# A change to a kernel

A Trainium2 kernel in raw Bass. Each change is traced through the code before it is run; then its result is given, and at the end why.

## The inputs

From the reference program:

~~~python
kernel_name = 'mk_seq_preln_d1_jaxref_r8_bb622b'
_drawn_inputs = setup_inputs
def setup_inputs(seed: int=0):
    np.random.seed(seed)
    _w = jnp.asarray
    def _L0_attn_setup():
        import jax, jax.numpy as jnp
        import numpy as np
        B, S, D, H = (4, 256, 128, 16)
        HD = D // H
        LN_EPS = 1e-05
        KERN_EPS = 1e-06
        def kernel_func(q, k):
            scores = jnp.einsum('bhqd,bhkd->bhqk', q, k) / jnp.sqrt(jnp.asarray(HD, q.dtype))
            w = jax.nn.relu(scores)
            return w / (jnp.sum(w, axis=-1, keepdims=True) + KERN_EPS)
        key = jax.random.key(seed)
        k1, k2, k3 = jax.random.split(key, 3)
        scale = 1.0 / np.sqrt(D)
        return {'x': jax.random.normal(k1, (B, S, D), dtype=jnp.float32), 'w_qkv': jax.random.normal(k2, (D, 3 * D), dtype=jnp.float32) * scale, 'w_out': jax.random.normal(k3, (D, D), dtype=jnp.float32) * scale, 'b_out': jnp.zeros((D,), dtype=jnp.float32), 'gamma': jnp.ones((D,), dtype=jnp.float32), 'beta': jnp.zeros((D,), dtype=jnp.float32)}
    _L0_attn_in = _L0_attn_setup()
    def _L0_ffn_setup():
        import jax, jax.numpy as jnp
        import numpy as np
        INPUT_SIZE = 128
        OUTPUT_SIZE = 128
        key = jax.random.key(seed)
        kx, kt, kp, ktn, kpn = jax.random.split(key, 5)
        x = jax.random.normal(kx, (8, 256, INPUT_SIZE), dtype=jnp.float32)
        theta = jax.random.normal(kt, (INPUT_SIZE, OUTPUT_SIZE), dtype=jnp.float32) * 0.02
        phi = jax.random.normal(kp, (INPUT_SIZE, OUTPUT_SIZE), dtype=jnp.float32) * 0.02
        theta_noise = jax.random.normal(ktn, (INPUT_SIZE, OUTPUT_SIZE), dtype=jnp.float32) * 0.01
        phi_noise = jax.random.normal(kpn, (INPUT_SIZE, OUTPUT_SIZE), dtype=jnp.float32) * 0.01
        return {'x': x, 'theta': theta, 'phi': phi, 'theta_noise': theta_noise, 'phi_noise': phi_noise}
    _L0_ffn_in = _L0_ffn_setup()
    _d = {'L0_attn_x': _L0_attn_in['x'], 'L0_attn_w_qkv': _L0_attn_in['w_qkv'], 'L0_attn_w_out': _L0_attn_in['w_out'], 'L0_attn_b_out': _L0_attn_in['b_out'], 'L0_attn_gamma': _L0_attn_in['gamma'], 'L0_attn_beta': _L0_attn_in['beta'], 'L0_ffn_theta': _L0_ffn_in['theta'], 'L0_ffn_phi': _L0_ffn_in['phi'], 'L0_ffn_theta_noise': _L0_ffn_in['theta_noise'], 'L0_ffn_phi_noise': _L0_ffn_in['phi_noise']}
    _x0 = _d['L0_attn_x']
    _d['L0_attn_x'] = jax.random.normal(jax.random.fold_in(jax.random.key(seed), 1), (1, 2048, 128), dtype=_x0.dtype)
    del _x0
    return _d
def setup_inputs(seed=0):
    import zlib
    import numpy as np
    out = dict(_drawn_inputs(seed))
    spreads = {'L0_attn_b_out': (0.0, 0.1), 'L0_attn_gamma': (1.0, 0.2), 'L0_attn_beta': (0.0, 0.1)}
    factors = {'L0_ffn_theta': 8.0, 'L0_ffn_theta_noise': 8.0}
    for name, (base, spread) in spreads.items():
        noise = np.random.default_rng([zlib.crc32(name.encode()), seed]).standard_normal(out[name].shape)
        drawn = base * np.exp(spread * noise) if base else spread * noise
        out[name] = jnp.asarray(drawn.astype(out[name].dtype))
    for name, factor in factors.items():
        out[name] = (out[name] * factor).astype(out[name].dtype)
    return out
~~~

## The kernel

This version passes the check below. Parts that the changes do not touch are left out, as marked.

~~~python
import math
from contextlib import ExitStack
import concourse.bass as bass
from concourse import mybir
F32 = mybir.dt.float32
F32R = mybir.dt.float32r
ALU = mybir.AluOpType
ACT = mybir.ActivationFunctionType
P = 128
S, D, H = 2048, 128, 16
HD = D // H
NT = S // P
TPC = 4
NC = NT // TPC
CW = TPC * P
G = 4
HPG = H // G
VW = 32
STEPS = G * NT
W_STEPS = 4
WARM_UP = 12
PSUM_PAIRS = 3
LN_EPS = 1e-5
DEN_EPS = 1e-6 * math.sqrt(HD)
TWO_PI = 2 * math.pi
ROUND = 1.5 * 2.0**23
TWO_PI_PARTS = (6.28125, 0.0019340515136718750, TWO_PI - 6.28125 - 0.0019340515136718750)
PI_BELOW = 3.1415925
NORM_SEQ = 2
POST_SEQ = 7
class Own:
    def __init__(self, engine, sem, base=0):
        self.engine, self.sem, self.base, self.n = engine, sem, base, 0
# ... lines 34 to 41 left out
def block_kernel(nc, x, w_qkv, w_out, b_out, gamma, beta, theta, phi, theta_noise, phi_noise, out):
# ... lines 43 to 45 left out
    with ctx:
        def sb(name, shape, dt=F32):
            return ctx.enter_context(nc.sbuf_tensor(name, shape, dt))
        def sem(name):
            return ctx.enter_context(nc.semaphore(name))
        ident = sb("ident", [P, P])
        x_sb = sb("x_sb", [P, NT, D])
        xn = sb("xn", [P, NT, D])
        x_beta = sb("x_beta", [P, NT, D])
# ... lines 55 to 60 left out
        beta_b = sb("beta_b", [P, D])
# ... lines 62 to 72 left out
        oT = sb("oT", [P, CW])
        y = sb("y", [P, TPC, D])
        x1 = sb("x1", [P, TPC, D])
        x1n = sb("x1n", [P, TPC, D])
        x1T = sb("x1T", [P, CW])
        sq = sb("sq", [P, TPC, 2, D])
        mag = sb("mag", [P, TPC, D])
        x2 = sb("x2", [P, TPC, D])
        angles = sb("angles", [P, 4, D])
        turns = sb("turns", [P, 2, D])
        ffn_w = sb("ffn_w", [P, 2, D])
        stats = sb("stats", [P, NT, 6])
        mv = sb("mv", [P, NT, 2])
        inv_var = sb("inv_var", [P, NT])
        rstd = sb("rstd", [P, NT])
        stats_p = sb("stats_p", [P, TPC, 6])
        mv_p = sb("mv_p", [P, TPC, 2])
        iv_p = sb("iv_p", [P, 2, TPC])
        spare = sb("spare", [P, 1])
        spare_act = sb("spare_act", [P, 1])
        rs_p = sb("rs_p", [P, 2, TPC])
        sc = [ctx.enter_context(nc.psum_tensor(f"sc{i}", [P, 2, CW], F32)) for i in range(PSUM_PAIRS)]
        pv = [ctx.enter_context(nc.psum_tensor(f"pv{i}", [P, CW], F32)) for i in range(2)]
        xT_bank = [sc[0][:, 0, :], sc[0][:, 1, :], pv[1][:, :], pv[1][:, :]]
# ... lines 97 to 110 left out
        centred = sem("centred")
        xn_ready = sem("xn_ready")
# ... lines 113 to 119 left out
        q_hi_ready = sem("q_hi_ready")
        q_lo_ready = sem("q_lo_ready")
        v_ready = sem("v_ready")
        k0_loaded = [sem(f"k0_loaded{c}") for c in range(NC)]
        k_loaded = [None] + [sem(f"k_loaded{g}") for g in range(1, G)]
        q_first = sem("q_first")
        q_loaded = [sem(f"q_loaded{g}") for g in range(G)]
        xb_ready = sem("xb_ready")
        trig_own = sem("trig_own")
        angles_ready = sem("angles_ready")
        ffn_w_ready = sem("ffn_w_ready")
        scores = [sem("scores_act"), sem("scores_dve")]
        relu = [sem("relu_act"), sem("relu_dve")]
        pv_done = sem("pv_done")
# ... lines 134 to 140 left out
        y_ready = sem("y_ready")
        post_own = [sem("post_own0"), sem("post_own1")]
        iv_ready = [sem("iv_ready0"), sem("iv_ready1")]
        rs_ready = [sem("rs_ready0"), sem("rs_ready1")]
        x1_ready = sem("x1_ready")
        x1n_ready = sem("x1n_ready")
        x1T_done = sem("x1T_done")
        x1T_ready = sem("x1T_ready")
        ffn_done = sem("ffn_done")
        sq_ready = sem("sq_ready")
        sum_ready = sem("sum_ready")
        mag_ready = sem("mag_ready")
        x2_ready = sem("x2_ready")
        stored = sem("stored")
        def chunk(c):
            return bass.ds(c * TPC, TPC)
        class Part:
            def __init__(self, j, half=None):
# ... lines 159 to 161 left out
                self.own = (post_own[half or 0], POST_SEQ * (0 if half else j))
                if half is None:
                    self.o_bank = self.y_bank = pv[1]
                    self.x1_bank = self.ffn_bank = pv[0]
                else:
                    self.pv_bank, self.o_bank = sc[half][:, 0, :], sc[half][:, 1, :]
                    self.y_bank = sc[2][:, half, :]
                    self.x1_bank, self.ffn_bank = self.pv_bank, self.o_bank
            def sl(self):
                return slice(self.lo, self.lo + self.tiles)
            def cols(self):
                return slice(self.lo * P, (self.lo + self.tiles) * P)
            def all(self):
                return range(self.lo, self.lo + self.tiles)
            def rows(self):
                return bass.ds(self.j * TPC + self.lo, self.tiles)
            def pairs(self):
                if self.half is None:
                    return [(2 * self.j, 0), (2 * self.j + 1, 2)]
                return [(2 * self.j + self.half, self.lo)]
        def row(v, d):
            return v[:, :].unsqueeze(1).to_broadcast([P, d, D])
        with nc.Block() as block:
            @block.sync
            def _(sp):
# ... lines 187 to 198 left out
                            src[32 * g:32 * g + 32, lo:lo + n].bitcast(F32),
                        ).then_inc(done, 16)
                def store(part):
                    sp.wait_ge(x2_ready, part.n + 1)
                    sp.dma_start(out_v[:, part.rows(), :], x2[:, part.sl(), :]).then_inc(stored, 16)
                def next_queries(c, g):
                    if isinstance(c, int):
                        sp.wait_ge(q_lo_ready, c + 2)
                    for s in scores:
                        sp.wait_ge(s, STEPS * c + NT * (g + 1))
                    replicate_q(c + 1, g)
                sp.dma_start(x_sb[:, 0:TPC, :], x_v[:, 0:TPC, :]).then_inc(x_loaded[0], 16)
# ... lines 211 to 244 left out
            def _(pool):
# ... lines 246 to 250 left out
                for n in range(3):
                    src = wqkv_sb[:, :].rearrange("p (h c d) -> p c h d", h=H, c=3)[:, n]
                    nc.gpsimd.tensor_copy(w3[:, n, :].rearrange("p (h d) -> p h d", h=H), src).then_inc(w3_ready, 1)
                def pad_v(g):
                    heads = slice(HPG * g, HPG * (g + 1))
                    nc.gpsimd.memset(v_sb[:, :, heads, HD + 1:VW], 0.0).then_inc(v_pad, 1)
                    nc.gpsimd.memset(v_sb[:, :, heads, HD:HD + 1], 1.0).then_inc(v_pad, 1)
                def normalise_x(c):
                    def tiles(v):
                        return v.to_broadcast([P, TPC, D])
                    pool.wait_ge(rstd_ready, c + 1)
                    nc.gpsimd.tensor_tensor(xn[:, chunk(c), :], x_sb[:, chunk(c), :],
                                            tiles(mv[:, chunk(c), 0:1]), ALU.subtract).then_inc(centred, 1)
                    pool.wait_ge(centred, c)
                    nc.gpsimd.tensor_tensor(xn[:, chunk(c), :], xn[:, chunk(c), :],
                                            tiles(rstd[:, chunk(c)].unsqueeze(2)), ALU.mult).then_inc(xn_ready, 1)
                pad_v(0)
                normalise_x(1)
                pool.wait_ge(q_hi_ready, 1)
                for j in (0, 2):
                    pool.dma_start(q_rep[j:P:4, 0, :].bitcast(F32), q_hi[0:32, 0:CW].bitcast(F32)).then_inc(q_first, 16)
                normalise_x(2)
                normalise_x(3)
                for g in range(1, G):
                    pad_v(g)
                pool.wait_ge(consts_loaded, 64)
                pool.wait_ge(xn_ready, NC)
                pool.wait_ge(xT_done, NC)
                for c in range(NC):
                    nc.gpsimd.tensor_tensor(xn[:, chunk(c), :], xn[:, chunk(c), :], row(bout_b, TPC),
                                            ALU.add).then_inc(xb_ready, 1)
                    nc.gpsimd.tensor_tensor(x_beta[:, chunk(c), :], x_sb[:, chunk(c), :], row(beta_b, TPC),
                                            ALU.add).then_inc(xb_ready, 1)
                def finish(part):
                    for n, t in part.pairs():
                        pool.wait_ge(sq_ready, n + 1)
                        nc.gpsimd.tensor_tensor(mag[:, t:t + 2, :], sq[:, t:t + 2, 0, :], sq[:, t:t + 2, 1, :],
                                                ALU.add).then_inc(sum_ready, 1)
                    pool.wait_ge(mag_ready, part.n + 1)
                    nc.gpsimd.tensor_tensor(x2[:, :, :], mag[:, :, :], x1[:, :, :], ALU.add).then_inc(x2_ready, 1)
                finish(Part(0))
                with pool.Fori(1, NC - 1) as c:
                    pool.wait_ge(x2_ready, c)
                    pool.wait_ge(stored, 16 * c)
                    finish(Part(c))
            @block.scalar
            def _(act):
                def root(c):
                    act.wait_ge(var_ready, c + 1)
                    nc.scalar.activation(rstd[:, chunk(c)], inv_var[:, chunk(c)], ACT.Sqrt).then_inc(rstd_ready, 1)
                def take_xT(c):
                    act.wait_ge(xT_done, c + 1)
                    nc.scalar.copy(xT[:, c * CW:(c + 1) * CW], xT_bank[c]).then_inc(xT_ready, 1)
                def take_k(c):
                    act.wait_ge(k_done, c + 1)
                    nc.scalar.copy(k_hi[:, c * CW:(c + 1) * CW], k_bank[c]).then_inc(k_hi_ready, 1)
                def take_q(c):
                    act.wait_ge(q_done, c + 1)
                    nc.scalar.copy(q_hi[:, c * CW:(c + 1) * CW], q_bank[c]).then_inc(q_hi_ready, 1)
# ... lines 310 to 323 left out
                def relu_step(c, s):
                    act.wait_ge(scores[0], STEPS * c + s + 1)
                    nc.scalar.activation(w_buf[:, s % W_STEPS, 0:2, :], sc[2 * s % PSUM_PAIRS][:, :, :],
                                         ACT.Relu).then_inc(relu[0], 1)
                def take_pv(m, bank):
                    act.wait_ge(pv_done, m + 1)
                    if not isinstance(m, int) or m > 0:
                        act.wait_ge(pvT_done, m)
                    nc.scalar.copy(pv_sb[:, :], bank[:, :]).then_inc(pv_out, 1)
                def trig():
                    act.wait_ge(angles_ready, 1)
                    nc.scalar.activation(ffn_w[:, :, :], angles[:, 0:2, :], ACT.Sin).then_inc(ffn_w_ready, 1)
                def sqrt_table():
                    nc.scalar.activation(spare_act[:, :], rstd[:, 0:1], ACT.Sqrt)
                def take_oT(part):
                    act.wait_ge(oT_done, part.n + 1)
                    nc.scalar.copy(oT[:, part.cols()], part.o_bank[:, 0:part.tiles * P]).then_inc(oT_ready, 1)
                def post_root(part, norm):
                    act.wait_ge(iv_ready[norm], part.n + 1)
                    nc.scalar.activation(rs_p[:, norm, part.sl()], iv_p[:, norm, part.sl()],
                                         ACT.Sqrt).then_inc(rs_ready[norm], 1)
                def take_x1T(part):
                    act.wait_ge(x1T_done, part.n + 1)
                    nc.scalar.copy(x1T[:, part.cols()], part.x1_bank[:, 0:part.tiles * P]).then_inc(x1T_ready, 1)
                def square(part, pair):
                    n, t = part.pairs()[pair]
                    act.wait_ge(ffn_done, n + 1)
                    nc.scalar.activation(sq[:, t:t + 2, :, :].rearrange("p t c d -> p (t c d)"),
                                         part.ffn_bank[:, :], ACT.Square).then_inc(sq_ready, 1)
                def magnitude(part):
                    act.wait_ge(sum_ready, part.pairs()[-1][0] + 1)
                    nc.scalar.activation(mag[:, part.sl(), :], mag[:, part.sl(), :], ACT.Sqrt).then_inc(mag_ready, 1)
                def after_pass(j):
                    part = Part(j)
                    return [((0, 6), lambda: take_oT(part)), ((0, 12), lambda: post_root(part, 0)),
                            ((1, 3), lambda: post_root(part, 1)), ((1, 8), lambda: take_x1T(part)),
                            ((1, 10), lambda: square(part, 0)), ((1, 12), lambda: square(part, 1)),
                            ((1, 14), lambda: magnitude(part))]
                def run_pass(c, hooks):
                    for g in range(G):
                        for k in range(NT):
                            relu_step(c, NT * g + k)
                            if k == 1 and not (isinstance(c, int) and c == 0 and g == 0):
                                take_pv(G * c + g - 1, pv[(g + 1) % 2])
                            for at, hook in hooks:
                                if at == (g, k):
                                    hook()
# ... lines 371 to 377 left out
                halves = [Part(NC - 1, 0), Part(NC - 1, 1)]
                act.wait_ge(pv_done, G * NC)
                act.wait_ge(pvT_done, G * NC - 1)
                for part in halves:
                    nc.scalar.copy(pv_sb[:, part.cols()], pv[1][:, part.cols()]).then_inc(pv_out, 1)
                for stage in (take_oT, lambda p: post_root(p, 0), lambda p: post_root(p, 1), take_x1T,
                              lambda p: square(p, 0), magnitude):
                    for part in halves:
                        stage(part)
            @block.vector
            def _(dve):
                own = Own(dve, ln_own)
                def statistics(c):
                    dve.wait_ge(x_loaded[c], 16)
                    for t in range(c * TPC, (c + 1) * TPC):
                        last = nc.vector.bn_stats(stats[:, t, :], x_sb[:, t, :])
# ... lines 394 to 399 left out
                def normalise_x(c):
                    dve.wait_ge(rstd_ready, c + 1)
                    for t in range(c * TPC, (c + 1) * TPC):
                        last = nc.vector.tensor_scalar(xn[:, t, :], x_sb[:, t, :], mv[:, t, 0:1], rstd[:, t:t + 1],
                                                       ALU.subtract, ALU.mult)
                    last.then_inc(xn_ready, 1)
# ... lines 406 to 410 left out
                def take_k(c):
                    low_part(k_lo, k_hi, k_hi_ready, k_lo_ready, c, k_bank[c])
                def take_q(c):
                    low_part(q_lo, q_hi, q_hi_ready, q_lo_ready, c, q_bank[c])
# ... lines 415 to 466 left out
                def post_stats(part, src):
                    for t in part.all():
                        last = nc.vector.bn_stats(stats_p[:, t, :], src[:, t, :])
                    part.chain(last)
                def post_inverse(part, norm):
                    nc.vector.memset(spare[:, :], 0.0)
                    for t in part.all():
                        last = nc.vector.bn_aggr(mv_p[:, t, :], stats_p[:, t, :])
                    part.chain(last)
                    part.chain(nc.vector.tensor_scalar_add(iv_p[:, norm, part.sl()], mv_p[:, part.sl(), 1], LN_EPS))
                    nc.vector.reciprocal(iv_p[:, norm, part.sl()],
                                         iv_p[:, norm, part.sl()]).then_inc(iv_ready[norm], 1)
                def times_gamma(part):
                    for t in part.all():
                        last = nc.vector.scalar_tensor_tensor(out=y[:, t, :], in0=y[:, t, :], scalar=mv_p[:, t, 0:1],
                                                              in1=gamma_b[:, :], op0=ALU.subtract, op1=ALU.mult)
                    part.chain.later(last)
                def first_residual(part):
                    dve.wait_ge(rs_ready[0], part.n + 1)
                    part.chain.wait()
                    for t in part.all():
                        last = nc.vector.scalar_tensor_tensor(
                            out=x1[:, t, :], in0=y[:, t, :], scalar=rs_p[:, 0, t:t + 1],
                            in1=x_beta[:, bass.ds(part.j * TPC + t, 1), :].rearrange("p o d -> p (o d)"),
                            op0=ALU.mult, op1=ALU.add)
                    last.then_inc(x1_ready, 1)
                    dve.wait_ge(x1_ready, part.n + 1)
                def normalise_x1(part):
                    dve.wait_ge(rs_ready[1], part.n + 1)
                    for t in part.all():
                        last = nc.vector.tensor_scalar(x1n[:, t, :], x1[:, t, :], mv_p[:, t, 0:1],
                                                       rs_p[:, 1, t:t + 1], ALU.subtract, ALU.mult)
                    last.then_inc(x1n_ready, 1)
                def start_chain(part):
                    part.chain = Own(dve, *part.own)
                    return part
                def after_pass(j):
                    part = start_chain(Part(j))
                    return [((0, 8), lambda: residual(part)), ((0, 9), lambda: post_stats(part, y)),
                            ((0, 10), lambda: post_inverse(part, 0)), ((0, 11), lambda: times_gamma(part)),
                            ((0, 13), lambda: first_residual(part)), ((0, 14), lambda: post_stats(part, x1)),
                            ((1, 1), lambda: post_inverse(part, 1)), ((1, 5), lambda: normalise_x1(part)),
                            ((3, 0), lambda: dve.wait_ge(x2_ready, part.n + 1))]
                def run_pass(c, hooks):
                    for g in range(G):
                        for k in range(NT):
                            relu_step(c, NT * g + k)
                            if k == 3 and not (isinstance(c, int) and c == 0 and g == 0):
                                normalise(G * c + g - 1, pv[(g + 1) % 2], (g - 1) % G, c=c)
                            for at, hook in hooks:
                                if at == (g, k):
                                    hook()
                own = Own(dve, trig_own)
                run_pass(0, [((0, 4), lambda: take_k(2)), ((0, 6), lambda: take_k(3)),
                             ((1, 8), lambda: take_q(1)), ((2, 8), lambda: take_q(2)),
                             ((3, 8), lambda: take_q(3))]
                         + [((1 + n // 8, 9 + n % 8 if n < 7 else n - 7), part)
                            for n, part in enumerate(trig_angles(own))])
                dve.wait_ge(xb_ready, 2 * NC)
                dve.wait_ge(consts_loaded, 64)
                with dve.Fori(1, NC) as c:
                    run_pass(c, after_pass(c - 1))
                halves = [start_chain(Part(NC - 1, 0)), start_chain(Part(NC - 1, 1))]
                def tail_sum(part):
                    dve.wait_ge(sq_ready, part.pairs()[0][0] + 1)
                    nc.vector.tensor_tensor(mag[:, part.sl(), :], sq[:, part.sl(), 0, :], sq[:, part.sl(), 1, :],
                                            ALU.add).then_inc(sum_ready, 1)
                def tail_finish(part):
                    dve.wait_ge(mag_ready, part.n + 1)
                    nc.vector.tensor_tensor(x2[:, part.sl(), :], mag[:, part.sl(), :], x1[:, part.sl(), :],
                                            ALU.add).then_inc(x2_ready, 1)
                for part in halves:
                    normalise(G * NC - 1 + part.half, part.pv_bank, G - 1, part.sl())
                for stage in (residual, lambda p: post_stats(p, y), lambda p: post_inverse(p, 0), times_gamma,
                              first_residual, lambda p: post_stats(p, x1), lambda p: post_inverse(p, 1),
                              normalise_x1):
                    for part in halves:
                        stage(part)
                dve.wait_ge(x2_ready, NC - 1)
                dve.wait_ge(stored, 16 * (NC - 1))
                for stage in (tail_sum, tail_finish):
                    for part in halves:
                        stage(part)
            @block.tensor
            def _(pe):
                def transpose_x(c):
                    pe.wait_ge(xn_ready, c + 1)
                    if c == 3:
                        pe.wait_ge(xT_ready, 3)
                    for t in range(TPC):
                        last = nc.tensor.transpose(xT_bank[c][:, t * P:(t + 1) * P], xn[:, c * TPC + t, :],
                                                   ident[:, :])
                    last.then_inc(xT_done, 1)
                def project_k(c):
                    if c == 2:
                        pe.wait_ge(xT_ready, 4)
                    elif c == 3:
                        pe.wait_ge(k_hi_ready, 3)
                        pe.wait_ge(k_lo_ready, 3)
                    else:
                        pe.wait_ge(xT_ready, c + 1)
                    nc.tensor.matmul(k_bank[c], w3[:, 1, :], xT[:, c * CW:(c + 1) * CW], start=True,
                                     stop=True).then_inc(k_done, 1)
                def project_q(c):
                    if c > 0:
                        pe.wait_ge(normed, c)
                    nc.tensor.matmul(q_bank[c], w3[:, 0, :], xT[:, c * CW:(c + 1) * CW], start=True,
                                     stop=True).then_inc(q_done, 1)
                def project_v(c):
                    if c == 2:
                        pe.wait_ge(k_hi_ready, 4)
                        pe.wait_ge(k_lo_ready, 4)
                    elif c == 3:
                        pe.wait_ge(v_ready, 3)
                    for t in range(TPC):
                        last = nc.tensor.matmul(v_bank[c][:, t * P:(t + 1) * P],
                                                xT[:, (c * TPC + t) * P:(c * TPC + t + 1) * P], w3[:, 2, :],
                                                start=True, stop=True)
                    last.then_inc(v_done, 1)
# ... lines 586 to 661 left out
                def transpose_tiles(bank, src, tiles, done):
                    for n, t in enumerate(tiles):
                        last = nc.tensor.transpose(bank[:, n * P:(n + 1) * P], src(t), ident[:, :])
                    last.then_inc(done, 1)
# ... lines 666 to 668 left out
                def transpose_o(part):
                    pe.wait_ge(normed, G * part.j + G + (part.half or 0))
                    transpose_tiles(part.o_bank, lambda t: o_sb[:, t, :], part.all(), oT_done)
                def project_out(part):
                    pe.wait_ge(oT_ready, part.n + 1)
                    for n, t in enumerate(part.all()):
                        last = nc.tensor.matmul(part.y_bank[:, n * P:(n + 1) * P], oT[:, t * P:(t + 1) * P],
                                                wout_sb[:, :], start=True, stop=True)
                    last.then_inc(proj_done, 1)
                def transpose_x1(part):
                    pe.wait_ge(x1n_ready, part.n + 1)
                    if part.half is None:
                        pe.wait_ge(normed, G * part.j + G + 1)
                    transpose_tiles(part.x1_bank, lambda t: x1n[:, t, :], part.all(), x1T_done)
                def ffn(part, pair):
                    n, t = part.pairs()[pair]
                    if pair == 0:
                        pe.wait_ge(x1T_ready, part.n + 1)
                    else:
                        pe.wait_ge(sq_ready, n)
                    for i in range(2):
                        last = nc.tensor.matmul(part.ffn_bank[:, i * 2 * D:(i + 1) * 2 * D],
                                                x1T[:, (t + i) * P:(t + i + 1) * P],
                                                ffn_w[:, :, :].rearrange("p c d -> p (c d)"), start=True, stop=True)
                    last.then_inc(ffn_done, 1)
                def after_pass(j):
                    part = Part(j)
                    return [((0, 5), lambda: transpose_o(part)), ((0, 7), lambda: project_out(part)),
                            ((1, 7), lambda: transpose_x1(part)), ((1, 9), lambda: ffn(part, 0)),
                            ((1, 11), lambda: ffn(part, 1))]
                def run_pass(c, hooks):
                    for s in range(STEPS):
                        score_step(c, s)
                        if s == 0:
                            if isinstance(c, int) and c == 0:
                                project_v(1)
                                transpose_x(2)
                            else:
                                value_step(c - 1, STEPS - 1)
                            continue
                        g, k = divmod(s - 1, NT)
                        if k == 2 and not (isinstance(c, int) and c == 0 and g == 0):
                            transpose_pv(G * c + g - 1, pv[(g + 1) % 2])
                        for at, hook in hooks:
                            if at == (g, k):
                                hook()
                        value_step(c, s - 1)
                run_pass(0, [((0, 1), lambda: transpose_x(3)), ((0, 3), lambda: project_k(2)),
                             ((0, 5), lambda: project_k(3)), ((0, 7), lambda: project_v(2)),
                             ((0, 9), lambda: project_v(3))]
                         + [((c, 7), lambda c=c: project_q(c)) for c in range(1, NC)])
                pe.wait_ge(consts_loaded, 64)
                pe.wait_ge(ffn_w_ready, 1)
                with pe.Fori(1, NC) as c:
                    run_pass(c, after_pass(c - 1))
                value_step(NC - 1, STEPS - 1)
                halves = [Part(NC - 1, 0), Part(NC - 1, 1)]
                for part in halves:
                    transpose_pv(G * NC - 1 + part.half, part.pv_bank, part.all())
                for stage in (transpose_o, project_out, transpose_x1, lambda p: ffn(p, 0)):
                    for part in halves:
                        stage(part)
_INS = ["x", "w_qkv", "w_out", "b_out", "gamma", "beta", "theta", "phi", "theta_noise", "phi_noise"]
def kernel(**inputs):
    import numpy as np
    import concourse.bacc as bacc
# ... lines 735 to 737 left out
    for name in _INS:
# ... lines 739 to 741 left out
        args.append(nc.dram_tensor(f"{name}_dram", a.shape, mybir.dt.from_np(a.dtype), kind="ExternalInput").ap())
    args.append(nc.dram_tensor("out_dram", (1, S, D), F32, kind="ExternalOutput").ap())
# ... lines 744 to 747 left out
~~~

## The check

Each version is built for the chip and then run in the instruction-level simulator with its race detector on. The run must end, and the outputs must be finite and agree with the reference within bounds. A version can fail by a data race, a semaphore race, a deadlock, NaN or inf, wrong values, a read of memory that it has not written, or a refusal by the build. The simulator fills memory that was never written with NaN and refuses most reads of bytes that still belong to an earlier tile.

## Change 1, to the kernel above

~~~diff
--- before.py
+++ after.py
@@ -19,6 +19,7 @@
 STEPS = G * NT
 W_STEPS = 4
 WARM_UP = 12
+TAIL_WARM_UP = 20
 PSUM_PAIRS = 3
 LN_EPS = 1e-5
 DEN_EPS = 1e-6 * math.sqrt(HD)
@@ -73,7 +74,6 @@
         oT = sb("oT", [P, CW])
         y = sb("y", [P, TPC, D])
         x1 = sb("x1", [P, TPC, D])
-        x1n = sb("x1n", [P, TPC, D])
         x1T = sb("x1T", [P, CW])
         sq = sb("sq", [P, TPC, 2, D])
         mag = sb("mag", [P, TPC, D])
@@ -81,6 +81,7 @@
         angles = sb("angles", [P, 4, D])
         turns = sb("turns", [P, 2, D])
         ffn_w = sb("ffn_w", [P, 2, D])
+        averager = sb("averager", [P, P])
         stats = sb("stats", [P, NT, 6])
         mv = sb("mv", [P, NT, 2])
         inv_var = sb("inv_var", [P, NT])
@@ -90,7 +91,7 @@
         iv_p = sb("iv_p", [P, 2, TPC])
         spare = sb("spare", [P, 1])
         spare_act = sb("spare_act", [P, 1])
-        rs_p = sb("rs_p", [P, 2, TPC])
+        rs_p = sb("rs_p", [P, TPC])
         sc = [ctx.enter_context(nc.psum_tensor(f"sc{i}", [P, 2, CW], F32)) for i in range(PSUM_PAIRS)]
         pv = [ctx.enter_context(nc.psum_tensor(f"pv{i}", [P, CW], F32)) for i in range(2)]
         xT_bank = [sc[0][:, 0, :], sc[0][:, 1, :], pv[1][:, :], pv[1][:, :]]
@@ -124,9 +125,13 @@
         k_loaded = [None] + [sem(f"k_loaded{g}") for g in range(1, G)]
         q_first = sem("q_first")
         q_loaded = [sem(f"q_loaded{g}") for g in range(G)]
+        x_centred = sem("x_centred")
         xb_ready = sem("xb_ready")
         trig_own = sem("trig_own")
         angles_ready = sem("angles_ready")
+        averager_ready = sem("averager_ready")
+        trig_done = sem("trig_done")
+        means_done = sem("means_done")
         ffn_w_ready = sem("ffn_w_ready")
         scores = [sem("scores_act"), sem("scores_dve")]
         relu = [sem("relu_act"), sem("relu_dve")]
@@ -141,9 +146,9 @@
         y_ready = sem("y_ready")
         post_own = [sem("post_own0"), sem("post_own1")]
         iv_ready = [sem("iv_ready0"), sem("iv_ready1")]
-        rs_ready = [sem("rs_ready0"), sem("rs_ready1")]
+        rs_ready = sem("rs_ready")
         x1_ready = sem("x1_ready")
-        x1n_ready = sem("x1n_ready")
+        mean_back = sem("mean_back")
         x1T_done = sem("x1T_done")
         x1T_ready = sem("x1T_ready")
         ffn_done = sem("ffn_done")
@@ -162,11 +167,11 @@
                 self.own = (post_own[half or 0], POST_SEQ * (0 if half else j))
                 if half is None:
                     self.o_bank = self.y_bank = pv[1]
-                    self.x1_bank = self.ffn_bank = pv[0]
+                    self.x1_bank = pv[0]
                 else:
                     self.pv_bank, self.o_bank = sc[half][:, 0, :], sc[half][:, 1, :]
                     self.y_bank = sc[2][:, half, :]
-                    self.x1_bank, self.ffn_bank = self.pv_bank, self.o_bank
+                    self.x1_bank = self.pv_bank
             def sl(self):
                 return slice(self.lo, self.lo + self.tiles)
             def cols(self):
@@ -175,10 +180,11 @@
                 return range(self.lo, self.lo + self.tiles)
             def rows(self):
                 return bass.ds(self.j * TPC + self.lo, self.tiles)
-            def pairs(self):
+            def pieces(self):
                 if self.half is None:
-                    return [(2 * self.j, 0), (2 * self.j + 1, 2)]
-                return [(2 * self.j + self.half, self.lo)]
+                    return [(2 * self.j + i, range(2 * i, 2 * i + 2), pv[0]) for i in range(2)]
+                return [(2 * (self.j + self.half) + i, range(self.lo + i, self.lo + i + 1), bank)
+                        for i, bank in enumerate((self.o_bank, self.y_bank))]
         def row(v, d):
             return v[:, :].unsqueeze(1).to_broadcast([P, d, D])
         with nc.Block() as block:
@@ -199,7 +205,7 @@
                             src[32 * g:32 * g + 32, lo:lo + n].bitcast(F32),
                         ).then_inc(done, 16)
                 def store(part):
-                    sp.wait_ge(x2_ready, part.n + 1)
+                    sp.wait_ge(x2_ready, part.n + 1 if part.half is None else part.j + 2 * part.half + 2)
                     sp.dma_start(out_v[:, part.rows(), :], x2[:, part.sl(), :]).then_inc(stored, 16)
                 def next_queries(c, g):
                     if isinstance(c, int):
@@ -255,15 +261,16 @@
                     heads = slice(HPG * g, HPG * (g + 1))
                     nc.gpsimd.memset(v_sb[:, :, heads, HD + 1:VW], 0.0).then_inc(v_pad, 1)
                     nc.gpsimd.memset(v_sb[:, :, heads, HD:HD + 1], 1.0).then_inc(v_pad, 1)
+                def means(c):
+                    return mv[:, chunk(c), 0:1].to_broadcast([P, TPC, D])
                 def normalise_x(c):
-                    def tiles(v):
-                        return v.to_broadcast([P, TPC, D])
                     pool.wait_ge(rstd_ready, c + 1)
                     nc.gpsimd.tensor_tensor(xn[:, chunk(c), :], x_sb[:, chunk(c), :],
-                                            tiles(mv[:, chunk(c), 0:1]), ALU.subtract).then_inc(centred, 1)
+                                            means(c), ALU.subtract).then_inc(centred, 1)
                     pool.wait_ge(centred, c)
                     nc.gpsimd.tensor_tensor(xn[:, chunk(c), :], xn[:, chunk(c), :],
-                                            tiles(rstd[:, chunk(c)].unsqueeze(2)), ALU.mult).then_inc(xn_ready, 1)
+                                            rstd[:, chunk(c)].unsqueeze(2).to_broadcast([P, TPC, D]),
+                                            ALU.mult).then_inc(xn_ready, 1)
                 pad_v(0)
                 normalise_x(1)
                 pool.wait_ge(q_hi_ready, 1)
@@ -273,26 +280,43 @@
                 normalise_x(3)
                 for g in range(1, G):
                     pad_v(g)
+                nc.gpsimd.memset(averager[:, :], 1 / D).then_inc(averager_ready, 1)
+                for c in range(NC):
+                    nc.gpsimd.tensor_tensor(x_beta[:, chunk(c), :], x_sb[:, chunk(c), :], means(c),
+                                            ALU.subtract).then_inc(x_centred, 1)
                 pool.wait_ge(consts_loaded, 64)
                 pool.wait_ge(xn_ready, NC)
                 pool.wait_ge(xT_done, NC)
                 for c in range(NC):
                     nc.gpsimd.tensor_tensor(xn[:, chunk(c), :], xn[:, chunk(c), :], row(bout_b, TPC),
                                             ALU.add).then_inc(xb_ready, 1)
-                    nc.gpsimd.tensor_tensor(x_beta[:, chunk(c), :], x_sb[:, chunk(c), :], row(beta_b, TPC),
+                    pool.wait_ge(x_centred, c + 1)
+                    nc.gpsimd.tensor_tensor(x_beta[:, chunk(c), :], x_beta[:, chunk(c), :], row(beta_b, TPC),
                                             ALU.add).then_inc(xb_ready, 1)
+                def mean_again(part):
+                    pool.wait_ge(x1_ready, part.n + 1)
+                    nc.gpsimd.tensor_tensor(x2[:, part.sl(), :], x1[:, part.sl(), :],
+                                            mv[:, part.rows(), 0:1].to_broadcast([P, part.tiles, D]),
+                                            ALU.add).then_inc(mean_back, 1)
                 def finish(part):
-                    for n, t in part.pairs():
+                    mean_again(part)
+                    for n, tiles, _ in part.pieces():
+                        sl = slice(tiles.start, tiles.stop)
                         pool.wait_ge(sq_ready, n + 1)
-                        nc.gpsimd.tensor_tensor(mag[:, t:t + 2, :], sq[:, t:t + 2, 0, :], sq[:, t:t + 2, 1, :],
+                        nc.gpsimd.tensor_tensor(mag[:, sl, :], sq[:, sl, 0, :], sq[:, sl, 1, :],
                                                 ALU.add).then_inc(sum_ready, 1)
-                    pool.wait_ge(mag_ready, part.n + 1)
-                    nc.gpsimd.tensor_tensor(x2[:, :, :], mag[:, :, :], x1[:, :, :], ALU.add).then_inc(x2_ready, 1)
+                    pool.wait_ge(mag_ready, 2 * part.n + 2)
+                    pool.wait_ge(mean_back, part.n + 1)
+                    nc.gpsimd.tensor_tensor(x2[:, :, :], x2[:, :, :], mag[:, :, :], ALU.add).then_inc(x2_ready, 1)
                 finish(Part(0))
                 with pool.Fori(1, NC - 1) as c:
                     pool.wait_ge(x2_ready, c)
                     pool.wait_ge(stored, 16 * c)
                     finish(Part(c))
+                pool.wait_ge(x2_ready, NC - 1)
+                pool.wait_ge(stored, 16 * (NC - 1))
+                for half in range(2):
+                    mean_again(Part(NC - 1, half))
             @block.scalar
             def _(act):
                 def root(c):
@@ -332,33 +356,37 @@
                     nc.scalar.copy(pv_sb[:, :], bank[:, :]).then_inc(pv_out, 1)
                 def trig():
                     act.wait_ge(angles_ready, 1)
-                    nc.scalar.activation(ffn_w[:, :, :], angles[:, 0:2, :], ACT.Sin).then_inc(ffn_w_ready, 1)
+                    nc.scalar.activation(ffn_w[:, :, :], angles[:, 0:2, :], ACT.Sin).then_inc(trig_done, 1)
                 def sqrt_table():
                     nc.scalar.activation(spare_act[:, :], rstd[:, 0:1], ACT.Sqrt)
                 def take_oT(part):
                     act.wait_ge(oT_done, part.n + 1)
                     nc.scalar.copy(oT[:, part.cols()], part.o_bank[:, 0:part.tiles * P]).then_inc(oT_ready, 1)
-                def post_root(part, norm):
-                    act.wait_ge(iv_ready[norm], part.n + 1)
-                    nc.scalar.activation(rs_p[:, norm, part.sl()], iv_p[:, norm, part.sl()],
-                                         ACT.Sqrt).then_inc(rs_ready[norm], 1)
+                def post_root(part):
+                    act.wait_ge(iv_ready[0], part.n + 1)
+                    nc.scalar.activation(rs_p[:, part.sl()], iv_p[:, 0, part.sl()], ACT.Sqrt).then_inc(rs_ready, 1)
                 def take_x1T(part):
                     act.wait_ge(x1T_done, part.n + 1)
                     nc.scalar.copy(x1T[:, part.cols()], part.x1_bank[:, 0:part.tiles * P]).then_inc(x1T_ready, 1)
-                def square(part, pair):
-                    n, t = part.pairs()[pair]
+                def square(part, i):
+                    n, tiles, bank = part.pieces()[i]
                     act.wait_ge(ffn_done, n + 1)
-                    nc.scalar.activation(sq[:, t:t + 2, :, :].rearrange("p t c d -> p (t c d)"),
-                                         part.ffn_bank[:, :], ACT.Square).then_inc(sq_ready, 1)
-                def magnitude(part):
-                    act.wait_ge(sum_ready, part.pairs()[-1][0] + 1)
-                    nc.scalar.activation(mag[:, part.sl(), :], mag[:, part.sl(), :], ACT.Sqrt).then_inc(mag_ready, 1)
+                    nc.scalar.activation(sq[:, tiles.start:tiles.stop, :, :].rearrange("p t c d -> p (t c d)"),
+                                         bank[:, 0:len(tiles) * 2 * D], ACT.Square).then_inc(sq_ready, 1)
+                def magnitude(part, i):
+                    n, tiles, _ = part.pieces()[i]
+                    if i == 0:
+                        act.wait_ge(iv_ready[1], part.n + 1)
+                    act.wait_ge(sum_ready, n + 1)
+                    for t in tiles:
+                        last = nc.scalar.activation(mag[:, t, :], mag[:, t, :], ACT.Sqrt, scale=iv_p[:, 1, t:t + 1])
+                    last.then_inc(mag_ready, 1)
                 def after_pass(j):
                     part = Part(j)
-                    return [((0, 6), lambda: take_oT(part)), ((0, 12), lambda: post_root(part, 0)),
-                            ((1, 3), lambda: post_root(part, 1)), ((1, 8), lambda: take_x1T(part)),
-                            ((1, 10), lambda: square(part, 0)), ((1, 12), lambda: square(part, 1)),
-                            ((1, 14), lambda: magnitude(part))]
+                    return [((0, 6), lambda: take_oT(part)), ((0, 12), lambda: post_root(part)),
+                            ((1, 5), lambda: take_x1T(part)),
+                            ((1, 7), lambda: square(part, 0)), ((1, 9), lambda: square(part, 1)),
+                            ((1, 11), lambda: magnitude(part, 0)), ((1, 13), lambda: magnitude(part, 1))]
                 def run_pass(c, hooks):
                     for g in range(G):
                         for k in range(NT):
@@ -380,8 +408,8 @@
                 act.wait_ge(pvT_done, G * NC - 1)
                 for part in halves:
                     nc.scalar.copy(pv_sb[:, part.cols()], pv[1][:, part.cols()]).then_inc(pv_out, 1)
-                for stage in (take_oT, lambda p: post_root(p, 0), lambda p: post_root(p, 1), take_x1T,
-                              lambda p: square(p, 0), magnitude):
+                for stage in (take_oT, post_root, take_x1T, lambda p: square(p, 0), lambda p: square(p, 1),
+                              lambda p: magnitude(p, 0), lambda p: magnitude(p, 1)):
                     for part in halves:
                         stage(part)
             @block.vector
@@ -482,21 +510,19 @@
                                                               in1=gamma_b[:, :], op0=ALU.subtract, op1=ALU.mult)
                     part.chain.later(last)
                 def first_residual(part):
-                    dve.wait_ge(rs_ready[0], part.n + 1)
+                    dve.wait_ge(rs_ready, part.n + 1)
                     part.chain.wait()
                     for t in part.all():
                         last = nc.vector.scalar_tensor_tensor(
-                            out=x1[:, t, :], in0=y[:, t, :], scalar=rs_p[:, 0, t:t + 1],
+                            out=x1[:, t, :], in0=y[:, t, :], scalar=rs_p[:, t:t + 1],
                             in1=x_beta[:, bass.ds(part.j * TPC + t, 1), :].rearrange("p o d -> p (o d)"),
                             op0=ALU.mult, op1=ALU.add)
                     last.then_inc(x1_ready, 1)
                     dve.wait_ge(x1_ready, part.n + 1)
-                def normalise_x1(part):
-                    dve.wait_ge(rs_ready[1], part.n + 1)
-                    for t in part.all():
-                        last = nc.vector.tensor_scalar(x1n[:, t, :], x1[:, t, :], mv_p[:, t, 0:1],
-                                                       rs_p[:, 1, t:t + 1], ALU.subtract, ALU.mult)
-                    last.then_inc(x1n_ready, 1)
+                def centre_ffn_w():
+                    dve.wait_ge(means_done, 1)
+                    both = ffn_w[:, :, :].rearrange("p c d -> p (c d)")
+                    nc.vector.tensor_tensor(both, both, pv[0][:, 0:2 * D], ALU.subtract).then_inc(ffn_w_ready, 1)
                 def start_chain(part):
                     part.chain = Own(dve, *part.own)
                     return part
@@ -505,7 +531,7 @@
                     return [((0, 8), lambda: residual(part)), ((0, 9), lambda: post_stats(part, y)),
                             ((0, 10), lambda: post_inverse(part, 0)), ((0, 11), lambda: times_gamma(part)),
                             ((0, 13), lambda: first_residual(part)), ((0, 14), lambda: post_stats(part, x1)),
-                            ((1, 1), lambda: post_inverse(part, 1)), ((1, 5), lambda: normalise_x1(part)),
+                            ((1, 1), lambda: post_inverse(part, 1)),
                             ((3, 0), lambda: dve.wait_ge(x2_ready, part.n + 1))]
                 def run_pass(c, hooks):
                     for g in range(G):
@@ -519,7 +545,7 @@
                 own = Own(dve, trig_own)
                 run_pass(0, [((0, 4), lambda: take_k(2)), ((0, 6), lambda: take_k(3)),
                              ((1, 8), lambda: take_q(1)), ((2, 8), lambda: take_q(2)),
-                             ((3, 8), lambda: take_q(3))]
+                             ((3, 8), lambda: take_q(3)), ((3, 13), centre_ffn_w)]
                          + [((1 + n // 8, 9 + n % 8 if n < 7 else n - 7), part)
                             for n, part in enumerate(trig_angles(own))])
                 dve.wait_ge(xb_ready, 2 * NC)
@@ -527,26 +553,28 @@
                 with dve.Fori(1, NC) as c:
                     run_pass(c, after_pass(c - 1))
                 halves = [start_chain(Part(NC - 1, 0)), start_chain(Part(NC - 1, 1))]
-                def tail_sum(part):
-                    dve.wait_ge(sq_ready, part.pairs()[0][0] + 1)
-                    nc.vector.tensor_tensor(mag[:, part.sl(), :], sq[:, part.sl(), 0, :], sq[:, part.sl(), 1, :],
+                def tail_sum(part, i):
+                    n, (t,), _ = part.pieces()[i]
+                    dve.wait_ge(sq_ready, n + 1)
+                    nc.vector.tensor_tensor(mag[:, t, :], sq[:, t, 0, :], sq[:, t, 1, :],
                                             ALU.add).then_inc(sum_ready, 1)
-                def tail_finish(part):
-                    dve.wait_ge(mag_ready, part.n + 1)
-                    nc.vector.tensor_tensor(x2[:, part.sl(), :], mag[:, part.sl(), :], x1[:, part.sl(), :],
-                                            ALU.add).then_inc(x2_ready, 1)
+                def tail_finish(part, i):
+                    n, (t,), _ = part.pieces()[i]
+                    if i == 0:
+                        dve.wait_ge(mean_back, part.n + 1)
+                    dve.wait_ge(mag_ready, n + 1)
+                    nc.vector.tensor_tensor(x2[:, t, :], x2[:, t, :], mag[:, t, :], ALU.add).then_inc(x2_ready, 1)
                 for part in halves:
                     normalise(G * NC - 1 + part.half, part.pv_bank, G - 1, part.sl())
                 for stage in (residual, lambda p: post_stats(p, y), lambda p: post_inverse(p, 0), times_gamma,
-                              first_residual, lambda p: post_stats(p, x1), lambda p: post_inverse(p, 1),
-                              normalise_x1):
+                              first_residual, lambda p: post_stats(p, x1), lambda p: post_inverse(p, 1)):
                     for part in halves:
                         stage(part)
                 dve.wait_ge(x2_ready, NC - 1)
-                dve.wait_ge(stored, 16 * (NC - 1))
                 for stage in (tail_sum, tail_finish):
                     for part in halves:
-                        stage(part)
+                        stage(part, 0)
+                        stage(part, 1)
             @block.tensor
             def _(pe):
                 def transpose_x(c):
@@ -676,26 +704,32 @@
                                                 wout_sb[:, :], start=True, stop=True)
                     last.then_inc(proj_done, 1)
                 def transpose_x1(part):
-                    pe.wait_ge(x1n_ready, part.n + 1)
+                    pe.wait_ge(x1_ready, part.n + 1)
                     if part.half is None:
                         pe.wait_ge(normed, G * part.j + G + 1)
-                    transpose_tiles(part.x1_bank, lambda t: x1n[:, t, :], part.all(), x1T_done)
-                def ffn(part, pair):
-                    n, t = part.pairs()[pair]
-                    if pair == 0:
+                    transpose_tiles(part.x1_bank, lambda t: x1[:, t, :], part.all(), x1T_done)
+                def ffn_means():
+                    pe.wait_ge(averager_ready, 1)
+                    pe.wait_ge(trig_done, 1)
+                    pe.wait_ge(q_hi_ready, NC)
+                    pe.wait_ge(q_lo_ready, NC)
+                    nc.tensor.matmul(pv[0][:, 0:2 * D], averager[:, :], ffn_w[:, :, :].rearrange("p c d -> p (c d)"),
+                                     start=True, stop=True).then_inc(means_done, 1)
+                def ffn(part, i):
+                    n, tiles, bank = part.pieces()[i]
+                    if i == 0:
                         pe.wait_ge(x1T_ready, part.n + 1)
-                    else:
+                    elif part.half is None:
                         pe.wait_ge(sq_ready, n)
-                    for i in range(2):
-                        last = nc.tensor.matmul(part.ffn_bank[:, i * 2 * D:(i + 1) * 2 * D],
-                                                x1T[:, (t + i) * P:(t + i + 1) * P],
+                    for m, t in enumerate(tiles):
+                        last = nc.tensor.matmul(bank[:, m * 2 * D:(m + 1) * 2 * D], x1T[:, t * P:(t + 1) * P],
                                                 ffn_w[:, :, :].rearrange("p c d -> p (c d)"), start=True, stop=True)
                     last.then_inc(ffn_done, 1)
                 def after_pass(j):
                     part = Part(j)
                     return [((0, 5), lambda: transpose_o(part)), ((0, 7), lambda: project_out(part)),
-                            ((1, 7), lambda: transpose_x1(part)), ((1, 9), lambda: ffn(part, 0)),
-                            ((1, 11), lambda: ffn(part, 1))]
+                            ((1, 4), lambda: transpose_x1(part)), ((1, 6), lambda: ffn(part, 0)),
+                            ((1, 8), lambda: ffn(part, 1))]
                 def run_pass(c, hooks):
                     for s in range(STEPS):
                         score_step(c, s)
@@ -716,7 +750,7 @@
                 run_pass(0, [((0, 1), lambda: transpose_x(3)), ((0, 3), lambda: project_k(2)),
                              ((0, 5), lambda: project_k(3)), ((0, 7), lambda: project_v(2)),
                              ((0, 9), lambda: project_v(3))]
-                         + [((c, 7), lambda c=c: project_q(c)) for c in range(1, NC)])
+                         + [((c, 7), lambda c=c: project_q(c)) for c in range(1, NC)] + [((3, 11), ffn_means)])
                 pe.wait_ge(consts_loaded, 64)
                 pe.wait_ge(ffn_w_ready, 1)
                 with pe.Fori(1, NC) as c:
@@ -725,7 +759,11 @@
                 halves = [Part(NC - 1, 0), Part(NC - 1, 1)]
                 for part in halves:
                     transpose_pv(G * NC - 1 + part.half, part.pv_bank, part.all())
-                for stage in (transpose_o, project_out, transpose_x1, lambda p: ffn(p, 0)):
+                for stage in (transpose_o, project_out):
+                    for part in halves:
+                        stage(part)
+                warm_up(TAIL_WARM_UP)
+                for stage in (transpose_x1, lambda p: ffn(p, 0), lambda p: ffn(p, 1)):
                     for part in halves:
                         stage(part)
 _INS = ["x", "w_qkv", "w_out", "b_out", "gamma", "beta", "theta", "phi", "theta_noise", "phi_noise"]
~~~

### Trace

1. The hunks in order:
- Constants: `TAIL_WARM_UP = 20`.
- SBUF: `x1n` goes, `averager` [P, P] comes, and `rs_p` shrinks to [P, TPC].
- Semaphores: `x_centred`, `averager_ready`, `trig_done`, `means_done` and `mean_back` are new. `rs_ready` is now a single semaphore and `x1n_ready` goes.
- `Part`: `ffn_bank` goes, and `pairs` becomes `pieces` with (count, tiles, bank).
- SP: the `x2_ready` threshold in `store` changes for halves.
- Pool: memset of `averager`, a two-step `x_beta`, `mean_again`, `finish` over pieces, and a tail of two `mean_again`.
- ACT: `trig` signals `trig_done`. There is one `post_root`, `square` and `magnitude` work by piece, and the hooks are moved.
- DVE: `normalise_x1` goes, `centre_ffn_w` comes at (3, 13), `tail_sum` and `tail_finish` work by piece, and the tail `stored` wait goes.
- PE: x1 is transposed directly, `ffn_means` is added at (3, 11), `ffn` works by piece, hooks move, and a tail warm-up is added.

2. Arithmetic. Does dropping `x1n` keep the value? (x1 − mean)·W equals x1·(W − column mean of W). The 1/D `averager` matmul gives that column mean on every partition. The factor rstd moves inside the root as `scale=iv_p[:, 1, t:t + 1]`, the reciprocal of variance plus epsilon. The skill page "ScalarE: Activation LUTs" gives func(scale·in + bias) with per-partition scale, so the root is of sum·inv_var. `x_beta` loses the row mean of x, which leaves the variance of x1 unchanged, and `mean_again` restores it in x2. The algebra holds.

3. `x_beta` and `averager`. Pool computes x_sb − mean with `x_centred` rising 1..4, then waits `x_centred, c + 1` before the in-place add. The means of all chunks stand behind the earlier `rstd_ready` waits up to 4. DVE reads only after `xb_ready` 8. The averager is read by PE after `averager_ready` 1. Closed.

4. `ffn_means` at (3, 11) of pass 0 writes columns 0..255 of `pv[0]`. Group 3 accumulates in `pv[1]`. Readers of q in that bank are covered by `q_hi_ready` and `q_lo_ready` at 4. DVE reads it after `means_done`, as the only PSUM input of its op, and PE waits `ffn_w_ready` before pass 1 can reuse `pv[0]`. The hook position of `trig` on ACT is left out. A position later than about (3, 12) would block, but nothing printed shows that, so it is not guessed at.

5. Loop passes, parts j = 0, 1, 2. `pieces` gives counts 2j and 2j+1 with tiles 0-1 and 2-3 in `pv[0]`. `ffn_done`, `sq_ready`, `sum_ready` and `mag_ready` each rise by 2 per part.
- j = 0: PE piece 1 waits `sq_ready` 1, and Pool waits 1 then 2. ACT magnitude waits `sum_ready` 1 then 2, and Pool waits `mag_ready` 2.
- j = 2: the same waits stand at 5 and 6.
In every engine the order is piece 0, then piece 1, so each count names its own piece.

6. x1 reuse. Is x1 rewritten at (0, 13) of the next pass while PE or Pool reads it? DVE waits `x2_ready, part.n + 1` at (3, 0). That increment follows mag, sum, sq, ffn, the x1T copy and the transpose, and also `mean_back`. The same chain covers `iv_p[:, 1]`. Closed.

7. x2 in the tail. DVE lost `stored, 16 * (NC - 1)`. Pool now waits `stored` 48 before `mean_again` on the halves, and DVE waits `mean_back` 4 and 5 (taking n as j + half; that line is left out, but the old thresholds fit it). x2 is protected. SP waits `x2_ready` 5 and 7: 3 from the loops plus two per half, with DVE finishing in order half 0 pieces 0, 1, then half 1. This agrees.

8. Tail counts. With j = 3, `2 * (self.j + self.half) + i` gives half 0: 6, 7; half 1: 8, 9. In which order does each engine issue the pieces?
- PE: `lambda p: ffn(p, 0), lambda p: ffn(p, 1)` is the outer loop, halves the inner. The order is (0,0), (1,0), (0,1), (1,1), so `ffn_done` goes 7, 8, 9, 10.
- ACT `square`: the same order. Square (0,0) waits 7. Square (1,0) waits 9, which over-waits but is reached, since between the halves' pieces PE waits only on `x1T_ready`, which ACT raises before any square. Square (0,1) waits 8, already past, and the 9 seen earlier covers its matmul. Square (1,1) waits 10. The reads of PSUM are ordered.

9. `sq_ready` increments then mean: 7 after (0,0), 8 after (1,0), 9 after (0,1), 10 after (1,1). DVE runs `stage(part, 0)` and `stage(part, 1)` within one half:
- `tail_sum` (0,0) waits 7: correct.
- `tail_sum` (0,1) has n = 7 and waits 8. Value 8 is given by square (1,0). The op reads `sq[:, 1, ...]`, which square (0,1) writes and announces with 9.
Does anything else order that read? DVE's preceding waits are `x2_ready` 3 and `sq_ready` 7. No `mag_ready` wait comes before it, and `iv_ready` is DVE's own signal. Nothing closes it: DVE can read tile 1 of `sq` while ACT is writing it, with tile 1 of part 2 as the stale content.
- `tail_sum` (1,0) waits 9 and (1,1) waits 10: both covered.

10. Does ACT get past these points? After the squares, magnitude (0,0) waits `sum_ready` 7. DVE order gives 7, 8, 9, 10 for (0,0), (0,1), (1,0), (1,1). Magnitude (1,0) waits 9, (0,1) waits 8, (1,1) waits 10. All are reached, so there is no deadlock.

11. `mag_ready`: 7 after (0,0), 8 after (1,0), 9 after (0,1). `tail_finish` (0,1) waits 8 and reads `mag[:, 1, :]`, while the in-place root of that tile signals 9. This is a second unordered pair of the same kind.

12. Remaining places. Tail ffn banks are `sc[half][:, 1]` and `sc[2][:, half]`. Their old readers (oT copy, residual) precede `x1_ready`, on which PE waits. The bank of `warm_up` is left out. SBUF shrinks by 2 KiB for `x1n` and grows by 512 bytes for `averager`, so space is no concern. Each of these semaphores has one incrementing engine in its phase, so the mismatch is not a semaphore race.

13. Weighing. The unordered read of `sq` tile 1 by `tail_sum` is structural on every schedule and is met first; the read of `mag` tile 1 follows. Wrong values could result as well, but the race detector should report the unordered access between ACT's write and DVE's read first. The hidden positions of `trig` and `warm_up` remain a small uncertainty. The forecast is a data race.

Verdict before the run: it fails with a data race (chance of passing: 4 in 100).

### Result

The version failed with a data race.

~~~text
RaceCondition: Single-core race (core 0)
READ(sq) without proper synchronization with prior op WRITE(sq) which is Activation instruction #331, but this READ is only synchronized with Activation instructions through #330.
Prior Instruction I-855 : ACT Activation wait:S[ffn_done]>=8 out=[dt.float32@sq_set+256:[[1024, 128], [1, 256]]] in=[dt.float32@sc2_set:[[1024, 128], [1, 256]], 0, 1, 0] func=ActivationFunctionType.Square  update:S[sq_ready]++1
Current Instruction I-1611 : DVE TensorTensor wait:S[sq_ready]>=8 out=[dt.float32@mag_set+128:[[512, 128], [1, 128]]] in=[dt.float32@sq_set+256:[[1024, 128], [1, 128]], dt.float32@sq_set+384:[[1024, 128], [1, 128]]] op=AluOpType.add  update:S[sum_ready]++1
~~~

## Trying a fix

Step 9 found this: the message's `sq_ready` >= 8 covers Activation #330 only, not #331, the square of tile 1; step 11 names its `mag` twin. A repair must number pieces as PE and ACT issue them and sum alike; half-by-half `tail_finish` keeps the `x2_ready` thresholds in `store`.

~~~diff
--- before.py
+++ after.py
@@ -184,5 +184,5 @@
                 if self.half is None:
                     return [(2 * self.j + i, range(2 * i, 2 * i + 2), pv[0]) for i in range(2)]
-                return [(2 * (self.j + self.half) + i, range(self.lo + i, self.lo + i + 1), bank)
+                return [(2 * self.j + self.half + 2 * i, range(self.lo + i, self.lo + i + 1), bank)
                         for i, bank in enumerate((self.o_bank, self.y_bank))]
         def row(v, d):
@@ -572,8 +572,10 @@
                         stage(part)
                 dve.wait_ge(x2_ready, NC - 1)
-                for stage in (tail_sum, tail_finish):
+                for i in range(2):
                     for part in halves:
-                        stage(part, 0)
-                        stage(part, 1)
+                        tail_sum(part, i)
+                for part in halves:
+                    tail_finish(part, 0)
+                    tail_finish(part, 1)
             @block.tensor
             def _(pe):
~~~

Half 0 now has counts 6 and 8, half 1 has 7 and 9, so `ffn_done`, `sq_ready`, `sum_ready` and `mag_ready` each pass 7 to 10 in the order of their waits. `tail_finish` waits 7, 9, 8, 10, all reached, and raises `x2_ready` to 5 after half 0 and 7 after half 1. The remaining risk is a fault later in the tail that the race hid, which looks small. Chance of passing: 90 in 100.

The patched version passed the check.

The run confirms that the two edits together remove the reported race and leave the tail counts consistent; neither was tested alone, and the patched version was not run on a chip. It cures the fault. "A repair must number pieces as PE and ACT issue them" is too strong: PE and ACT could instead issue half by half under the old numbers, or each piece could count on a semaphore of its own. On `mag_ready` the waits of `tail_finish` come as 7, 9, 8, 10, not in the order of the increments; the wait for 8 is then already met. Given up: half 0's second `tail_sum` now follows half 1's first.

## Why change 1 failed

The rule is from the code: a wait for n on a shared semaphore covers an event that itself increments it only if that increment is sure to be among the first n. Before the change each half had one piece, numbered in the order of issue.

A chip could be harmed too. The Trainium skill's "Trainium Architecture — The Big Picture" says engines synchronize only through semaphores and calls unsynced access a real hazard; VectorE could sum stale squares. That harm is not run.

The trace in hindsight. Step 9 decided it, and its count argument holds. Its list of DVE's waits leaves out `rs_ready`, which ACT raises before any square of the tail and which so covers none of them. Step 11 named a second fault of the same kind, which the message does not reach. The patched version lacks it because the new numbers make each count on `mag_ready` name its own root; the new order of `tail_sum` is what makes the counts on `sum_ready` agree with them. Step 4 (place of `trig`, the q bank), step 7 (`n` of a half) and step 12 (bank of `warm_up`, `residual`) rested partly on left-out lines. The patch leaves those lines alone and passes, so the check raises no objection there.

To carry over. When a change splits work into numbered pieces counted on one semaphore, list the order in which each producing engine increments it and check that each piece's own increment is among the first n for which its consumer waits, or that an earlier wait of the consumer covers it, in the tail as well as in the loop.
